# A change to a kernel

A Trainium2 kernel in raw Bass. Each change is traced through the code before it is run; then its result is given, and at the end why.

## The inputs

From the reference program:

~~~python
kernel_name = 'mk_gnn_resnorm_d4_gnn_r32_0ad430'
~~~

The reference program's inputs, by name, type and shape:

~~~text
x: float32 [3125, 128]
src: int32 [53125]
dst: int32 [53125]
edge_attr_20: float32 [53125, 20]
edge_attr_64: float32 [53125, 64]
edge_weight: float32 [53125]
L0_gnn_eps: float32 [4]
L0_gnn_W1: float32 [4, 32, 128]
L0_gnn_b1: float32 [4, 32]
L0_gnn_g1: float32 [4, 32]
L0_gnn_bt1: float32 [4, 32]
L0_gnn_W2: float32 [4, 32, 32]
L0_gnn_b2: float32 [4, 32]
L0_gnn_g2: float32 [4, 32]
L0_gnn_bt2: float32 [4, 32]
L0_gnn_W3: float32 [4, 128, 32]
L0_gnn_b3: float32 [4, 128]
L1_gnn_W1: float32 [128, 320]
L1_gnn_b1: float32 [128]
L1_gnn_W2: float32 [128, 128]
L1_gnn_b2: float32 [128]
L1_gnn_U1: float32 [128, 256]
L1_gnn_c1: float32 [128]
L1_gnn_U2: float32 [128, 128]
L1_gnn_c2: float32 [128]
L2_gnn_W1: float32 [3, 128, 256]
L2_gnn_W2: float32 [3, 256, 128]
L2_gnn_gamma: float32 [3, 256]
L2_gnn_beta: float32 [3, 256]
L2_gnn_t: float32 [3]
L3_gnn_W_in: float32 [128, 128]
L3_gnn_b_in: float32 [128]
L3_gnn_W_f: float32 [128, 20]
L3_gnn_b_f: float32 [128]
L3_gnn_W_out: float32 [128, 128]
L3_gnn_b_out: float32 [128]
~~~

## The kernel

This version passes the check below. Parts that the changes do not touch are left out, as marked.

~~~python
import numpy as np
import concourse.bass as bass
import concourse.mybir as mybir
from contextlib import ExitStack
F32, BF16, F16 = mybir.dt.float32, mybir.dt.bfloat16, mybir.dt.float16
I32, I16 = mybir.dt.int32, mybir.dt.int16
ALU = mybir.AluOpType
ACT = mybir.ActivationFunctionType
AX = mybir.AxisListType
N = 3125
E = 53125
D = 128
P = 125
NT = N // P
NC = E // P
# ... lines 16 to 18 left out
NW = (N + WN - 1) // WN
# ... lines 20 to 34 left out
ROW = 24
# ... lines 36 to 43 left out
EW, PAIR = 128, 2
PAIRS = -(-E // (PAIR * EW))
TP = PAIRS // 2
MW = 64
MT = -(-N // MW)
VISITS = PAIRS + MT - 1
KB, RING, LAG = 3, 4, 2
EDGE_VISITS, SLOTS, DEPTH = PAIRS + NT - 1, 8, 4
assert PAIRS == 2 * TP and VISITS == 256 and EDGE_VISITS % 8 == 0 and N - (MT - 1) * MW < MW
RW = 6
class Steps:
    def __init__(self, eng, sem, base=0, apart=False):
        self.eng, self.sem, self.base, self.n, self.apart = eng, sem, base, 0, apart
# ... lines 57 to 62 left out
class Words:
    def __init__(self, region, at=0, end=None):
        self.region, self.at, self.end = region, at, end or region.shape[1]
    def __call__(self, rows, cols, dt=F32):
        words = cols if dt in (F32, I32) else (cols + 1) // 2
        ap = self.region[:, self.at:self.at + words]
        self.at += words
        assert self.at <= self.end, (self.at, self.end)
        return (ap if dt == F32 else ap.bitcast(dt))[0:rows, 0:cols]
def build(nc, a, out):
    ctx = ExitStack()
    with ctx, nc.allow_non_contiguous_dma(reason="small columns"):
# ... lines 75 to 90 left out
        pay = ctx.enter_context(nc.sbuf_tensor("pay", [P, 2 * SC * ROW], F32))
        ps = ctx.enter_context(nc.psum_tensor("ps", [128, 8, 512], F32))
# ... lines 93 to 95 left out
        edge_rows = nc.dram_tensor("edge_rows", (PAIR * PAIRS * EW, ROW), F32, kind="Internal").ap()
# ... lines 97 to 121 left out
def prepare(G, keep):
    nc, a, sem, work, ranges, ident, ps = (G[k] for k in ("nc", "a", "sem", "work", "ranges", "ident", "ps"))
# ... lines 124 to 133 left out
    place, earlier, chosen, hot = ([o_(P, n, dt) for _ in range(2)] for n, dt in (
        (NC + 1, F32), (NC + 1, F32), (NC, F32), (NC, BF16)))
# ... lines 136 to 147 left out
    before, rest = w_(P, P, BF16), w_(P, P, BF16)
# ... lines 149 to 157 left out
    with nc.Block() as block:
# ... lines 159 to 235 left out
        def _(eng):
# ... lines 237 to 249 left out
            lo3, up3 = (x.unsqueeze(2).to_broadcast([CR, NKEY, CJ]) for x in (lo, up))
            mn3, mx3 = (cmm[:, k * CJ:(k + 1) * CJ].unsqueeze(1).to_broadcast([CR, NKEY, CJ]) for k in (0, 1))
            id3, rv3 = (x.unsqueeze(1).to_broadcast([CR, NKEY, CJ]) for x in (chunk_id, chunk_rev))
# ... lines 253 to 281 left out
            step(eng.tensor_tensor(g3, chunk_id.unsqueeze(2).to_broadcast([CR, CJ, NW]),
                                   reach.unsqueeze(1).to_broadcast([CR, CJ, NW]), ALU.is_gt))
            step(eng.tensor_reduce(of_win, g3, axis=AX.X, op=ALU.add))
            step(eng.tensor_tensor(gx, win_id.unsqueeze(1).to_broadcast([CR, CJ, NW + 1]),
                                   of_win.unsqueeze(2).to_broadcast([CR, CJ, NW + 1]), ALU.is_equal))
            step(eng.tensor_tensor(hx, gx, ahead.unsqueeze(1).to_broadcast([CR, CJ, NW + 1]), ALU.mult))
# ... lines 288 to 300 left out
            for b, h in MOVES:
                eng.tensor_tensor(key_v[:, h * HALF:(h + 1) * HALF].rearrange("p (v w) -> p v w", w=NW),
                                  ps[0:P, b, 0:HALF].rearrange("p (v w) -> p v w", w=NW),
                                  base_w.unsqueeze(1).to_broadcast([P, F // 2, NW]), ALU.subtract)
# ... lines 305 to 309 left out
            def hots(k, h):
                eng.tensor_scalar(hot[k], hi, bin_id[:, bass.ds(h, 1)], None, ALU.is_equal).then_inc(s_hot, 1)
# ... lines 312 to 323 left out
            hots(0, 0)
            hots(1, 1)
            scan(0, 0)
            with eng.Fori(1, NB // 2) as i:
                hots(0, i * 2)
                scan(1, nc.s_assert_within(i * 2 - 1, 1, NB - 1))
                hots(1, i * 2 + 1)
# ... lines 331 to 333 left out
            floor_div(hi, pos_f, EW)
            step(eng.scalar_tensor_tensor(pos_f, hi, -float(EW), pos_f, ALU.mult, ALU.add))
            eng.scalar_tensor_tensor(place_i, pos_f, float(PAIR * PAIRS), hi, ALU.mult, ALU.add)
def adjacency(G, keep):
    nc, sem, work, ps, adj_all, adj, places, over_d = (
        G[k] for k in ("nc", "sem", "work", "ps", "adj_all", "adj", "places", "over_d"))
# ... lines 340 to 359 left out
    with nc.Block() as block:
# ... lines 361 to 373 left out
        def _(eng):
            eng.wait_ge(s_const, 4)
            def body(g, parity, n):
                for k in range(n):
                    eng.wait_ge(s_used, g * GV + k * F + F)
                    at = low3[:, :, bass.ds(g * WG + k, 1)]
                    eng.tensor_tensor(lows[k].rearrange("p (v c) -> p v c", c=P),
                                      low_iota.unsqueeze(1).to_broadcast([P, F, P]), at.to_broadcast([P, F, P]),
# ... lines 382 to 389 left out
            with eng.Fori(0, count) as i:
                word = eng.value_load(over[0:1, bass.ds(i, 1)], min_val=0, max_val=(NC << 8) + NW - 1)
                c, w = nc.s_assert_within(word >> 8, 0, NC), nc.s_assert_within(word & 255, 0, NW - 1)
# ... lines 393 to 434 left out
def gin(G):
    nc, a, sem, small, ident, ps, adj, T = (G[k] for k in ("nc", "a", "sem", "small", "ident", "ps", "adj", "T"))
# ... lines 437 to 449 left out
    X, S, zb, h = T[1], T[2], T[3][0:GH, :], T[2][0:GH, :]
# ... lines 451 to 459 left out
    with nc.Block() as block:
        @block.sync
        def _(eng):
            for dst, src in ((T[0], a["x"]), (w1, a["gin_w1"]), (w2, a["gin_w2"]), (w3, a["gin_w3"]),
                             (b3, a["gin_b3"]),
                             (eps, a["gin_eps"].rearrange("(o l) -> o l", o=1).to_broadcast([D, GL]))):
# ... lines 466 to 594 left out
def layernorm(G, save_degree=False, fetch=None):
    nc, sem, small, ident, ps, T, deg_row = (G[k] for k in ("nc", "sem", "small", "ident", "ps", "T", "deg_row"))
# ... lines 597 to 605 left out
    with nc.Block() as block:
# ... lines 607 to 632 left out
        def _(eng):
# ... lines 634 to 643 left out
            for g, tiles in groups:
                for i, s in enumerate(tiles):
                    ins = eng.matmul(ps[:, g, i * P:(i + 1) * P], inv[:, s:s + 1].to_broadcast([P, D]),
# ... lines 647 to 658 left out
def edge_mlp(G):
    nc, a, sem, work, small, ident, ps, T, p_rows, deg_row, x_kept, pay = (
        G[k] for k in ("nc", "a", "sem", "work", "small", "ident", "ps", "T", "p_rows", "deg_row", "x_kept", "pay"))
# ... lines 662 to 666 left out
    gathered, dst_f = l_(EW, RING * PAIR * D), l_(EW, PAIR * PAIRS)
    rows = [l_(EW, PAIR * D) for _ in range(2)]
    kmat = [l_(128, PAIR * EW) for _ in range(KB)]
    tile_v = l_(EW, VISITS)
    node, iota = l_(MW, 1), l_(EW, MW)
# ... lines 672 to 680 left out
    passed = h_(TP, 2 * VISITS, BF16)
    s_ = Words(small)
    src_i = s_(EW, PAIR * PAIRS, I32)
    hot_all = s_(EW, 2 * PAIR * MW)
# ... lines 685 to 687 left out
    iota_v = s_(TP, VISITS)
# ... lines 689 to 691 left out
    last, group_id = s_(TP, 2, I32), s_(TP, 2)
    last_f = last.bitcast(F32)
    one16 = s_(TP, EW, BF16)
    PROD = [ps[0:EW, b, 0:PAIR * D] for b in range(2)]
    SUM = [ps[:, 4 + b, 0:MW] for b in range(2)]
    PASSED = ps[0:EW, 3, 0:VISITS]
# ... lines 698 to 705 left out
    s_km = [sem(f"edges_loaded_{b}") for b in range(KB)]
# ... lines 707 to 710 left out
    def visits_of(eng, v, n):
        at = visit[0:1, max(v, 0):min(v + n, VISITS)]
        _, words = nc.values_load_multi_w_load_instructions(
            at, engines=[eng.engine], min_val=0, max_val=(MT - 1) * 512 + PAIR * (PAIRS - 1),
            skip_runtime_bounds_check_because="each word is made of a pair below PAIRS and a tile below the tile count")
        return dict(zip(range(max(v, 0), min(v + n, VISITS)), words))
    WITHIN = "both parts of a visit's word are bounded by the way the table is made"
    def column_of(word):
        return nc.s_assert_within(word & 511, 0, PAIR * (PAIRS - 1), skip_runtime_bounds_check_because=WITHIN)
    def slot_of(word, slots):
        return nc.s_assert_within(word & (PAIR * (slots - 1)), 0, PAIR * (slots - 1),
                                  skip_runtime_bounds_check_because=WITHIN)
    def tile_of(word):
        return nc.s_assert_within(word >> 9, 0, MT - 1, skip_runtime_bounds_check_because=WITHIN)
    with nc.Block() as block:
        @block.sync
        def _(eng):
            e3 = a["dst_all"][0:PAIR * EW * PAIRS].rearrange("(g e) -> g e", e=PAIR * EW)[:, PAIR * EW - 1:PAIR * EW]
# ... lines 729 to 734 left out
            eng.dma_start(b1, a["mlp_b1"].rearrange("(o c) -> o c", o=1).to_broadcast([MW, D])).then_inc(s_b1, 16)
# ... lines 736 to 744 left out
            eng.dma_start(qw3[FE:128, 0:HELD, :],
                          a["mlp_w1e"].unsqueeze(1).to_broadcast([FE, HELD, D])).then_inc(s_late, 16)
            eng.wait_ge(s_tab, 1)
            for v in range(VISITS):
                if v % 8 == 0:
                    words = visits_of(eng, v, 8)
                c, b = column_of(words[v]), v % KB
                if v >= KB:
                    eng.wait_ge(s_prod, v - KB + 1)
                eng.dma_start(kmat[b][0:MW, :].bitcast(I32),
                              a["dst_all"].rearrange("(o e) -> o e", o=1)[:, bass.ds(c * EW, PAIR * EW)]
                              .to_broadcast([MW, PAIR * EW])).then_inc(s_km[b], 16)
                eng.dma_start(kmat[b][MW:128, :],
                              a["edge_attr_64"][:, bass.ds(c * EW, PAIR * EW)]).then_inc(s_km[b], 16)
        @block.gpsimd
        def _(eng):
            imprecise = dict(allow_small_or_imprecise_dtypes=True)
            eng.iota(group_id, pattern=[[1, 2]], base=0, channel_multiplier=2, **imprecise).then_inc(s_const, 1)
            eng.iota(iota_v, pattern=[[1, VISITS]], base=0, channel_multiplier=0, **imprecise).then_inc(s_const, 1)
            eng.memset(one16, 1.0).then_inc(s_const, 1)
            eng.memset(qw3[0:MW, MT - 1, :], 0.0).then_inc(s_qw, 1)
            eng.wait_ge(s_qrow, NQ)
            eng.wait_ge(s_kept, 16)
            eng.iota(node, pattern=[[0, 1]], base=0, channel_multiplier=1, **imprecise).then_inc(s_place, 1)
            eng.iota(iota, pattern=[[1, MW]], base=0, channel_multiplier=0, **imprecise).then_inc(s_place, 1)
            eng.iota(tile_v, pattern=[[1, VISITS]], base=0, channel_multiplier=0, **imprecise).then_inc(s_place, 1)
            eng.wait_ge(s_src, 16)
            eng.wait_ge(s_tab, 1)
            eng.wait_ge(s_prow, 16 * NGR)
            for g in range(PAIRS + LAG):
                if g < PAIRS:
                    if g >= RING:
                        n = eng.value_load(done[0:1, g - RING:g - RING + 1], min_val=1, max_val=VISITS)
                        eng.wait_ge(s_add, nc.s_assert_within(n, 1, VISITS))
                        eng.nop(nofuse=True)
                    for k in range(PAIR):
                        at = (g % RING * PAIR + k) * D
                        c = g * PAIR + k
                        eng.indirect_dma_start(gathered[:, at:at + D], None, p_rows[:, :],
                                               bass.IndirectOffsetOnAxis(ap=src_i[:, c:c + 1], axis=0)
                                               ).then_inc(s_g[g % RING], 16)
                if g >= LAG:
                    eng.wait_ge(s_g[(g - LAG) % RING], 16 * PAIR * ((g - LAG) // RING + 1))
                    eng.nop(nofuse=True).then_inc(s_gd, 1)
        @block.vector
        def _(eng):
            step = Steps(eng, s_t)
            def tiles_of(out):
                step(eng.tensor_scalar(out, out, 1.0 / MW, 0.5 / MW - 0.5, ALU.mult, ALU.add))
                step(eng.tensor_scalar(out, out, MAGIC, -MAGIC, ALU.add, ALU.add))
            eng.wait_ge(s_last, 32)
            eng.wait_ge(s_const, 3)
            step(eng.tensor_copy(last_f, last))
            tiles_of(last_f)
            step(eng.tensor_tensor(last_f, last_f, group_id, ALU.add))
            for j in range(2):
                ins = eng.tensor_scalar(passed[:, j * VISITS:(j + 1) * VISITS], iota_v, last_f[:, j:j + 1], None,
                                        ALU.is_gt)
            ins.then_inc(s_pass, 1)
            step(eng.tensor_copy(done_f, done))
            tiles_of(done_f)
            step(eng.scalar_tensor_tensor(done_f, iota_v[0:1, 0:PAIRS], 1.0, done_f, ALU.add, ALU.add))
            step(eng.tensor_copy(done, done_f))
            eng.wait_ge(s_count, 1)
            step(eng.tensor_scalar(iota_v[0:1, :], iota_v[0:1, :], 512.0, None, ALU.mult))
            eng.scalar_tensor_tensor(visit, PASSED[0:1, :], PAIR - 512.0, iota_v[0:1, :],
                                     ALU.mult, ALU.add).then_inc(s_tab, 1)
            eng.wait_ge(s_b1, 16)
            eng.wait_ge(s_qw, 1)
            for n, (g, tiles) in enumerate(quads):
                w0, n_w, tall = tiles[0], len(tiles), min(MW, N - tiles[0] * MW)
                eng.wait_ge(s_qrow, n + 1)
                if w0 == 0:
                    eng.wait_ge(s_kept, 16)
                eng.tensor_tensor(qw3[0:tall, w0:w0 + n_w, :],
                                  ps[0:tall, 4 + g % 4, 0:n_w * D].rearrange("p (s c) -> p s c", c=D),
                                  b1[0:tall, :].unsqueeze(1).to_broadcast([tall, n_w, D]), ALU.add).then_inc(s_q, 1)
            eng.wait_ge(s_dst, 16)
            eng.tensor_copy(dst_f, dst_f.bitcast(I32)).then_inc(s_f, 1)
            eng.wait_ge(s_prow, 16 * NGR)
            eng.memset(R, 0.0).then_inc(s_clear, 1)
            eng.wait_ge(s_place, 3)
            eng.wait_ge(s_tab, 1)
            eng.wait_ge(s_f, 1)
            step(eng.tensor_tensor(tile_v, tile_v, PASSED, ALU.subtract))
# ... lines 830 to 840 stand in the diff
                    ins = eng.tensor_scalar(hot[v % 2][:, k * MW:(k + 1) * MW], iota, tile_v[:, v:v + 1],
                                            dst_f[:, bass.ds(c + k, 1)], ALU.add, ALU.is_equal)
                ins.then_inc(s_hot, 1)
            def add(v, word):
                eng.wait_ge(s_gd, nc.s_assert_within((word & 511) >> 1, 0, PAIRS - 1,
                                                     skip_runtime_bounds_check_because=WITHIN) + 1)
                eng.wait_ge(s_prod, v + 1)
                if v >= 2:
                    eng.wait_ge(s_tot, v - 1)
                eng.nop(nofuse=True)
                eng.tensor_tensor(rows[v % 2], PROD[v % 2], gathered[:, bass.ds(slot_of(word, RING) * D, PAIR * D)],
                                  ALU.add).then_inc(s_add, 1)
            def collect(v, word):
                eng.wait_ge(s_tot, v + 1)
                if v:
                    eng.wait_ge(s_r, v)
# ... lines 857 to 872 stand in the diff
            eng.dma_start(x_kept[:, :], x).then_inc(s_kept, 16)
            eng.dma_start(qw3[FE:128, HELD:MT, :],
                          a["mlp_w1e"].unsqueeze(1).to_broadcast([FE, MT - HELD, D])).then_inc(s_w1e, 16)
            for n, (g, tiles) in enumerate(groups):
                eng.wait_ge(s_rows, n + 1)
                eng.activation(stage[g], ps[0:P, g % 4, 0:len(tiles) * D], ACT.Copy).then_inc(s_p, 1)
            for v in range(VISITS):
                eng.wait_ge(s_add, v + 1)
                eng.activation(rows[v % 2], rows[v % 2], ACT.Relu).then_inc(s_relu, 1)
        @block.tensor
        def _(eng):
            eng.wait_ge(s_w, 32)
            for n, (g, tiles) in enumerate(groups):
                if n >= 4:
                    eng.wait_ge(s_p, n - 3)
                for i, s in enumerate(tiles):
                    ins = eng.matmul(ps[0:P, g % 4, i * D:(i + 1) * D], x[:, s * P:(s + 1) * P], wa, start=True, stop=True)
                ins.then_inc(s_rows, 1)
            for n, (g, tiles) in enumerate(quads):
                if n >= 4:
                    eng.wait_ge(s_q, n - 3)
                if n == 3:
                    eng.wait_ge(s_p, NGR)
                    eng.wait_ge(s_pass, 1)
                    for j in range(2):
                        tall = TP - j
                        ins = eng.matmul(PASSED, one16[0:tall, :], passed[0:tall, j * VISITS:(j + 1) * VISITS],
                                         start=j == 0, stop=j == 1)
                    ins.then_inc(s_count, 1)
                for i, w in enumerate(tiles):
                    tall = min(MW, N - w * MW)
                    ins = eng.matmul(ps[0:tall, 4 + g % 4, i * D:(i + 1) * D], x[:, w * MW:w * MW + tall], wb,
                                     start=True, stop=True)
                ins.then_inc(s_qrow, 1)
            eng.wait_ge(s_q, NQ)
            eng.wait_ge(s_w1e, 16)
            eng.wait_ge(s_late, 16)
            eng.wait_ge(s_tab, 1)
            eng.nop(nofuse=True)
            def products(v, word):
                b, w = v % KB, tile_of(word)
                eng.wait_ge(s_ht, v + 1)
                if v >= 2:
                    eng.wait_ge(s_add, v - 1)
                for k in range(PAIR):
                    ins = eng.matmul(PROD[v % 2][:, k * D:(k + 1) * D], kmat[b][:, k * EW:(k + 1) * EW],
                                     qw[:, bass.ds(w * D, D)], start=True, stop=True)
                ins.then_inc(s_prod, 1)
            def total(v):
                eng.wait_ge(s_hot, v + 1)
                eng.wait_ge(s_relu, v + 1)
                if v >= 2:
                    eng.wait_ge(s_r, v - 1)
                for k in range(PAIR):
# ... lines 927 to 939 stand in the diff
    b2, c1, c2 = n_(1, D), n_(D, 1), n_(D, 1)
    deg, agg, out = T[1][0:1, :], T[1], T[1]
    s_load, s_back, s_m, s_mo = (sem(n) for n in ("weights_loaded", "x_back", "messages_ready", "messages_read_out"))
    s_u, s_uo, s_o = sem("hidden_ready"), sem("hidden_read_out"), sem("update_ready")
    with nc.Block() as block:
        @block.sync
        def _(eng):
            for dst, src in ((w2, a["mlp_w2"]), (u1a, a["mlp_u1a"]), (u1b, a["mlp_u1b"]), (u2, a["mlp_u2"]),
                             (b2, a["mlp_b2"].rearrange("(o c) -> o c", o=1)), (deg, deg_row),
                             (c1, a["mlp_c1"].rearrange("(c o) -> c o", o=1)),
                             (c2, a["mlp_c2"].rearrange("(c o) -> c o", o=1))):
                eng.dma_start(dst, src).then_inc(s_load, 16)
            eng.dma_start(x, x_kept[:, :]).then_inc(s_back, 16)
        @block.tensor
        def _(eng):
            eng.wait_ge(s_load, 128)
            for j, c0, cw in PIECES:
                eng.matmul(ps[:, j, 0:cw], w2, R[:, c0:c0 + cw], start=True, stop=False)
                eng.matmul(ps[:, j, 0:cw], b2, deg[:, c0:c0 + cw], start=False, stop=True).then_inc(s_m, 1)
            eng.wait_ge(s_back, 16)
            for j, c0, cw in PIECES:
                eng.wait_ge(s_mo, j + 1)
                eng.matmul(ps[:, j, 0:cw], u1b, agg[:, c0:c0 + cw], start=True, stop=False)
                eng.matmul(ps[:, j, 0:cw], u1a, x[:, c0:c0 + cw], start=False, stop=True).then_inc(s_u, 1)
            for j, c0, cw in PIECES:
                eng.wait_ge(s_uo, j + 1)
                eng.matmul(ps[:, j, 0:cw], u2, R[:, c0:c0 + cw], start=True, stop=True).then_inc(s_o, 1)
        @block.vector
        def _(eng):
            for j, c0, cw in PIECES:
                eng.wait_ge(s_m, j + 1)
                eng.tensor_copy(agg[:, c0:c0 + cw], ps[:, j, 0:cw]).then_inc(s_mo, 1)
            for j, c0, cw in PIECES:
                eng.wait_ge(s_o, j + 1)
                eng.tensor_scalar(out[:, c0:c0 + cw], ps[:, j, 0:cw], c2, None, ALU.add)
        @block.scalar
        def _(eng):
            for j, c0, cw in PIECES:
                eng.wait_ge(s_u, j + 1)
                eng.activation(R[:, c0:c0 + cw], ps[:, j, 0:cw], ACT.Relu, bias=c1).then_inc(s_uo, 1)
def genconv(G):
    nc, a, sem, small, ranges, ident, ps, adj, T, x_kept = (
        G[k] for k in ("nc", "a", "sem", "small", "ranges", "ident", "ps", "adj", "T", "x_kept"))
    pay, places, edge_rows = G["pay"], G["places"], G["edge_rows"]
    acc, x, z, den = T
    h1 = [T[2], T[3]]
    w2 = T[0][:, 0:2 * D].rearrange("p (k c) -> p k c", k=2)
    s_ = Words(small)
    parts = [s_(P, 3 * D, BF16) for _ in range(2)]
    e = [s_(D, P) for _ in range(2)]
    m, rest = s_(D, P), s_(P, D)
    w1 = s_(D, AH)
    vec = s_(D, 4)
    t_all = s_(D, AL)
    logits, eps_t = s_(D, 2), s_(D, 1)
    ext, lim, spread, top = s_(D, 2), s_(D, 2), s_(D, 1), s_(D, 1)
    shift_s, t_l, before_f, steps_f = s_(D, 1), s_(D, 1), s_(1, 1), s_(1, 1)
    stats, mv, sd, scale, shift, tmp, epsc = (s_(D, n) for n in (6 * NP, 2, 1, 2, 2, 1, 1))
    greatest, shift_z = s_(D, NP), s_(D, 1)
    place = s_(P, 2 * SC, I32)
    spare = s_(PAIR * PAIRS * EW - E, ROW)
    pay3 = pay[:, :].rearrange("p (k f) -> p k f", f=ROW)
    SETS = range(2)
    TURNS = NC // (2 * SC)
    EACH = TURNS // AL
# ... lines 1005 to 1031 left out
    with nc.Block() as block:
        @block.sync
        def _(eng):
            eng.dma_start(t_all, a["agg_t"].rearrange("(o l) -> o l", o=1).to_broadcast([D, AL])).then_inc(s_t, 16)
            eng.dma_start(x_kept[:, :], T[0]).then_inc(s_saved, 16)
            eng.wait_ge(s_spare, 2)
            eng.dma_start(edge_rows.rearrange("(p c) f -> p c f", p=EW)[E % EW:EW, PAIR * PAIRS - 1, :],
# ... lines 1039 to 1059 left out
        def _(eng):
            def scatter(q, b, n=SC):
                eng.wait_ge(s_pay[b], q * 32 + 32)
                eng.nop(nofuse=True)
                for k in range(b * SC, b * SC + n):
                    eng.indirect_dma_start(edge_rows[:, :], bass.IndirectOffsetOnAxis(ap=place[:, k:k + 1], axis=0),
                                           pay[:, k * ROW:(k + 1) * ROW], None).then_inc(s_sc[b], 16)
# ... lines 1067 to 1082 left out
        def _(eng):
# ... lines 1084 to 1087 left out
            eng.memset(spare.bitcast(I32)[:, SRC_C:ROW], N - 1).then_inc(s_spare, 1)
# ... lines 1089 to 1308 left out
                                ins.then_inc(s_used, 1)
                        transpose(0, 0)
                        def both(s, k, first, last):
                            if not last:
                                transpose(s + 1, 1 - k)
                            products(s, k, first, last)
                        tiles(eng, both)
                for k in range(2):
                    for j, c0, cw in PIECES:
                        if k == 0:
                            eng.wait_ge(s_h, l * NP + j + 1)
                            if j == 0:
                                eng.wait_ge(s_w1, l * 32 + 32)
                        else:
                            eng.wait_ge(s_h1o, l * (2 * NP) + j + 1)
                        eng.matmul(ps[:, j, 0:cw], w1[:, k * D:(k + 1) * D], x[:, c0:c0 + cw],
                                   start=True, stop=True).then_inc(s_h1, 1)
                eng.wait_ge(s_w2, l * 16 + 16)
                for j, c0, cw in PIECES:
                    eng.wait_ge(s_r1, l * (2 * NP) + 2 * j + 2)
                    eng.matmul(ps[:, j, 0:cw], w2[:, 0, :], h1[0][:, c0:c0 + cw], start=True, stop=False)
                    eng.matmul(ps[:, j, 0:cw], w2[:, 1, :], h1[1][:, c0:c0 + cw], start=False,
                               stop=True).then_inc(s_x, 1)
                eng.wait_ge(s_xa, (l + 1) * len(ACT_P) + 1)
                eng.wait_ge(s_xv, (l + 1) * len(DVE_P) + 1)
                eng.nop(nofuse=True).then_inc(s_fin, 1)
def interaction_store(G):
    free = Words(G["adj_words"])
    rows_t = free(EW, PAIR * PAIRS * ROW)
    last, done = free(TP, 2, I32), free(1, PAIRS, I32)
    w_in, b_in, w_out, b_out = free(D, D), free(EW, D), free(D, D), free(D, 1)
    return dict(free=free, rows_t=rows_t, last=last, done=done, w_in=w_in, b_in=b_in, w_out=w_out, b_out=b_out)
def fetch_rows(G, store, eng, queue, signal):
    a, edge_rows = G["a"], G["edge_rows"]
    er = edge_rows.rearrange("(p c) f -> p (c f)", p=EW)
    half = PAIR * PAIRS * ROW // 2
    if queue == 0:
        ends = edge_rows.rearrange("(p g k) f -> p g k f", g=PAIRS, k=PAIR)[EW - 1, :, PAIR - 1, SRC_C:SRC_C + 1].bitcast(I32)
        eng.dma_start(store["w_in"], a["int_w_in"]).then_inc(signal, 16)
        eng.dma_start(store["b_in"], a["int_b_in"].rearrange("(o c) -> o c", o=1).to_broadcast([EW, D])).then_inc(signal, 16)
        eng.dma_start(store["last"], ends.rearrange("(p j) o -> p (j o)", j=2)).then_inc(signal, 16)
        eng.dma_start(store["done"], ends.rearrange("g o -> o g")).then_inc(signal, 16)
        eng.dma_start(store["w_out"], a["int_w_out"]).then_inc(signal, 16)
        eng.dma_start(store["b_out"], a["int_b_out"].rearrange("(c o) -> c o", o=1)).then_inc(signal, 16)
    at = queue * half
    eng.dma_start(store["rows_t"][:, at:at + half], er[:, at:at + half]).then_inc(signal, 16)
def interaction(G, store):
    nc, a, sem, work, small, ident, ps, T = (
        G[k] for k in ("nc", "a", "sem", "work", "small", "ident", "ps", "T"))
    h_rows = G["h_rows"]
    x, S = T[0], T[2]
    free, rows_t, last, done, w_in, b_in, w_out, b_out = (store[k] for k in (
        "free", "rows_t", "last", "done", "w_in", "b_in", "w_out", "b_out"))
    row3 = rows_t.rearrange("p (c f) -> p c f", f=ROW)
    row3_i = rows_t.bitcast(I32).rearrange("p (c f) -> p c f", f=ROW)
    last_f, done_f = last.bitcast(F32), done.bitcast(F32)
    groups = [(g, range(4 * g, min(NT, 4 * g + 4))) for g in range((NT + 3) // 4)]
    NGR = len(groups)
    stage = [free(P, 4 * D) for _ in groups]
    gathered = free(EW, SLOTS * PAIR * D)
    soft, msg, hot = ([free(EW, PAIR * n) for _ in range(DEPTH)] for n in (D, D, P))
    attr_t = [free(PAIR * ROW, EW) for _ in range(DEPTH)]
    attr = [free(EW, PAIR * ROW) for _ in range(DEPTH)]
    iota, tile_v, w_f = free(EW, P), free(EW, EDGE_VISITS), free(PAIR * ROW, PAIR * D)
    group_id, one16, passed, iota_v = free(TP, 2), free(TP, EW, BF16), free(TP, 2 * EDGE_VISITS, BF16), free(TP, EDGE_VISITS)
# ... lines 1374 to 1380 stand in the diff
    s_const, s_wz, s_load, s_half = sem("constants_ready"), sem("weights_zeroed"), sem("weights_loaded"), sem("half_ready")
    s_rows, s_h, s_hrow = sem("rows_ready"), sem("h_read_out"), sem("h_rows_written")
    s_t, s_pass, s_count, s_tab, s_clear, s_one = (sem(n) for n in (
        "table_step", "passed_ready", "passed_counted", "visits_ready", "sums_cleared", "rows_completed"))
    s_g = [sem(f"rows_gathered_{b}") for b in range(SLOTS)]
    s_av = [sem(f"attributes_copied_{b}") for b in range(DEPTH)]
    s_gd, s_tr, s_at, s_prod, s_abs, s_exp, s_ln, s_sp, s_msg, s_hot, s_tot, s_r = (sem(n) for n in (
        "groups_gathered", "transposed", "attributes_ready", "filter_product", "magnitude_ready", "exp_ready",
        "log_ready", "softplus_ready", "message_ready", "hots_ready", "pair_summed", "tile_added"))
    A_MAX = 40.0
    def visits_of(eng, v, n):
        at = visit[0:1, max(v, 0):min(v + n, EDGE_VISITS)]
        _, words = nc.values_load_multi_w_load_instructions(
            at, engines=[eng.engine], min_val=0, max_val=(NT - 1) * 512 + PAIR * (PAIRS - 1),
            skip_runtime_bounds_check_because="each word is made of a pair below PAIRS and a tile below the tile count")
        return dict(zip(range(max(v, 0), min(v + n, EDGE_VISITS)), words))
    WITHIN = "both parts of a visit's word are bounded by the way the table is made"
    def column_of(word):
        return nc.s_assert_within(word & 511, 0, PAIR * (PAIRS - 1), skip_runtime_bounds_check_because=WITHIN)
    def slot_of(word, slots):
        return nc.s_assert_within(word & (PAIR * (slots - 1)), 0, PAIR * (slots - 1),
                                  skip_runtime_bounds_check_because=WITHIN)
    def tile_of(word):
        return nc.s_assert_within(word >> 9, 0, NT - 1, skip_runtime_bounds_check_because=WITHIN)
    with nc.Block() as block:
        @block.sync
        def _(eng):
            h_view = h_rows.rearrange("(s p) c -> p s c", p=P)
            for g, tiles in groups[0::2]:
                eng.wait_ge(s_h, g + 1)
                eng.dma_start(h_view[:, tiles[0]:tiles[-1] + 1, :],
                              stage[g][:, 0:len(tiles) * D].rearrange("p (s c) -> p s c", c=D)).then_inc(s_hrow, 16)
            eng.wait_ge(s_hrow, 16 * NGR)
            eng.wait_ge(s_one, 2)
            eng.wait_ge(s_tab, 1)
            for v in range(EDGE_VISITS):
                if v % 8 == 0:
                    words = visits_of(eng, v, 8)
                if v >= DEPTH:
                    eng.wait_ge(s_tr, v - DEPTH + 1)
                eng.dma_start(attr[v % DEPTH], rows_t[:, bass.ds(column_of(words[v]) * ROW, PAIR * ROW)]
                              ).then_inc(s_av[v % DEPTH], 16)
        @block.gpsimd
        def _(eng):
            imprecise = dict(allow_small_or_imprecise_dtypes=True)
            eng.iota(group_id, pattern=[[1, 2]], base=0, channel_multiplier=2, **imprecise).then_inc(s_const, 1)
            eng.iota(iota_v, pattern=[[1, EDGE_VISITS]], base=0, channel_multiplier=0, **imprecise).then_inc(s_const, 1)
            eng.memset(one16, 1.0).then_inc(s_const, 1)
            eng.memset(w_f, 0.0).then_inc(s_wz, 1)
            eng.iota(tile_v, pattern=[[1, EDGE_VISITS]], base=0, channel_multiplier=0, **imprecise).then_inc(s_const, 1)
            eng.iota(iota, pattern=[[1, P]], base=0, channel_multiplier=0, **imprecise).then_inc(s_const, 1)
            eng.memset(S, 0.0).then_inc(s_clear, 1)
            eng.wait_ge(s_tab, 1)
            eng.wait_ge(s_hrow, 16 * NGR)
            for g in range(PAIRS + LAG):
                if g < PAIRS:
                    if g >= SLOTS:
                        n = eng.value_load(done[0:1, g - SLOTS:g - SLOTS + 1], min_val=1, max_val=EDGE_VISITS)
                        eng.wait_ge(s_msg, nc.s_assert_within(n, 1, EDGE_VISITS))
                        eng.nop(nofuse=True)
                    for k in range(PAIR):
                        at = (g % SLOTS * PAIR + k) * D
                        c = g * PAIR + k
                        eng.indirect_dma_start(gathered[:, at:at + D], None, h_rows[:, :],
                                               bass.IndirectOffsetOnAxis(ap=row3_i[:, c, DST_C:DST_C + 1], axis=0)
                                               ).then_inc(s_g[g % SLOTS], 16)
# ... lines 1447 to 1450 left out
        def _(eng):
# ... lines 1452 to 1456 left out
            for g, tiles in groups:
                n = len(tiles)
                eng.wait_ge(s_rows, g + 1)
                eng.tensor_tensor(stage[g][:, 0:n * D].rearrange("p (s c) -> p s c", c=D),
                                  ps[0:P, g % 4, 0:n * D].rearrange("p (s c) -> p s c", c=D),
                                  b_in[0:P, :].unsqueeze(1).to_broadcast([P, n, D]), ALU.add).then_inc(s_h, 1)
# ... lines 1463 to 1485 left out
            def hots(v, word):
                c = column_of(word)
                if v >= DEPTH:
                    eng.wait_ge(s_tot, v - DEPTH + 1)
                for k in range(PAIR):
                    ins = eng.tensor_scalar(hot[v % DEPTH][:, k * P:(k + 1) * P], iota, tile_v[:, v:v + 1],
                                            rows_t[:, bass.ds((c + k) * ROW + SRC_C, 1)], ALU.add, ALU.is_equal)
                ins.then_inc(s_hot, 1)
            def message(v, word):
                b, c, at = v % DEPTH, column_of(word), slot_of(word, SLOTS)
# ... lines 1496 to 1498 left out
                eng.wait_ge(s_gd, nc.s_assert_within((word & 511) >> 1, 0, PAIRS - 1,
                                                     skip_runtime_bounds_check_because=WITHIN) + 1)
                eng.nop(nofuse=True)
                for k in range(PAIR):
                    ins = eng.scalar_tensor_tensor(msg[b][:, k * D:(k + 1) * D], soft[b][:, k * D:(k + 1) * D],
                                                   rows_t[:, bass.ds((c + k) * ROW + RCUT_C, 1)],
                                                   gathered[:, bass.ds((at + k) * D, D)], ALU.mult, ALU.mult)
                ins.then_inc(s_msg, 1)
            def collect(v, word):
# ... lines 1508 to 1510 left out
                r = S[:, bass.ds(tile_of(word) * P, P)]
                eng.tensor_tensor(r, r, SUM[v % 2], ALU.add).then_inc(s_r, 1)
            words = {}
            for v in range(EDGE_VISITS):
                if v % 8 == 0:
                    words = {k: words[k] for k in words if k >= v - 2}
                    words.update(visits_of(eng, v, 8))
                hots(v, words[v])
                message(v, words[v])
                if v >= 2:
                    collect(v - 2, words[v - 2])
            for v in (EDGE_VISITS - 2, EDGE_VISITS - 1):
                collect(v, words[v])
        @block.scalar
        def _(eng):
# ... lines 1526 to 1530 left out
            eng.wait_ge(s_wz, 1)
            for k in range(PAIR):
                cols = w_f[:, k * D:(k + 1) * D]
                eng.dma_start(cols[k * ROW:k * ROW + FR, :], a["int_w_f"]).then_inc(s_load, 16)
                eng.dma_start(cols[k * ROW + FR:k * ROW + FR + 1, :],
                              a["int_b_f"].rearrange("(o c) -> o c", o=1)).then_inc(s_load, 16)
            eng.preload_act_table_set("natural_log_exp_and_others")
            eng.wait_ge(s_half, 1)
            def attributes(v):
                eng.wait_ge(s_tr, v + 1)
                if v >= DEPTH:
                    eng.wait_ge(s_prod, v - DEPTH + 1)
                eng.activation(attr_t[v % DEPTH], TR[v % 2], ACT.Copy).then_inc(s_at, 1)
            def logs(v):
                b = v % DEPTH
                eng.wait_ge(s_prod, v + 1)
                if v >= DEPTH:
                    eng.wait_ge(s_msg, v - DEPTH + 1)
                eng.activation(soft[b], PROD[b], ACT.Abs).then_inc(s_abs, 1)
                eng.wait_ge(s_abs, v + 1)
                eng.activation(soft[b], soft[b], ACT.Exp, scale=-1.0).then_inc(s_exp, 1)
                eng.wait_ge(s_exp, v + 1)
                eng.activation(soft[b], soft[b], ACT.Ln, bias=half[0:EW, :], scale=0.5).then_inc(s_ln, 1)
            attributes(0)
            attributes(1)
            logs(0)
            for v in range(EDGE_VISITS):
                if v + 2 < EDGE_VISITS:
                    attributes(v + 2)
                if v + 1 < EDGE_VISITS:
                    logs(v + 1)
        @block.tensor
        def _(eng):
            for g, tiles in groups:
                if g >= 4:
                    eng.wait_ge(s_h, g - 3)
                for i, s in enumerate(tiles):
                    ins = eng.matmul(ps[0:P, g % 4, i * D:(i + 1) * D], x[:, s * P:(s + 1) * P], w_in,
                                     start=True, stop=True)
                ins.then_inc(s_rows, 1)
            eng.wait_ge(s_pass, 1)
            for j in range(2):
                tall = TP - j
                ins = eng.matmul(PASSED, one16[0:tall, :], passed[0:tall, j * EDGE_VISITS:(j + 1) * EDGE_VISITS],
                                 start=j == 0, stop=j == 1)
            ins.then_inc(s_count, 1)
            eng.wait_ge(s_h, NGR)
            eng.wait_ge(s_tab, 1)
            eng.wait_ge(s_load, 32 * PAIR)
            def front(v):
                eng.wait_ge(s_av[v % DEPTH], 16 * (v // DEPTH + 1))
                if v >= 2:
                    eng.wait_ge(s_at, v - 1)
                eng.transpose(TR[v % 2], attr[v % DEPTH], ident[0:EW, 0:EW]).then_inc(s_tr, 1)
            def product(v):
                eng.wait_ge(s_at, v + 1)
                if v >= DEPTH:
                    eng.wait_ge(s_sp, v - DEPTH + 1)
                eng.matmul(PROD[v % DEPTH], attr_t[v % DEPTH], w_f, start=True, stop=True).then_inc(s_prod, 1)
            def total(v):
                b = v % DEPTH
                eng.wait_ge(s_hot, v + 1)
                eng.wait_ge(s_msg, v + 1)
                if v >= 2:
                    eng.wait_ge(s_r, v - 1)
                for k in range(PAIR):
# ... lines 1597 to 1610 stand in the diff
    s_o, s_e, s_m, s_l, s_b = (sem(n) for n in ("output_product", "exp_ready", "product_bounded", "log_ready",
                                                "bias_ready"))
    b_low, e = s_(D, 1), T[1]
    with nc.Block() as block:
        @block.tensor
        def _(eng):
            for j, c0, cw in PIECES:
                eng.matmul(ps[:, j, 0:cw], w_out, S[:, c0:c0 + cw], start=True, stop=True).then_inc(s_o, 1)
        @block.scalar
        def _(eng):
            for j, c0, cw in PIECES:
                eng.wait_ge(s_m, j + 1)
                eng.activation(e[:, c0:c0 + cw], e[:, c0:c0 + cw], ACT.Exp).then_inc(s_e, 1)
            for j, c0, cw in PIECES:
                eng.wait_ge(s_e, j + 1)
                eng.activation(e[:, c0:c0 + cw], e[:, c0:c0 + cw], ACT.Ln, bias=half, scale=0.5).then_inc(s_l, 1)
        @block.vector
        def _(eng):
            eng.tensor_scalar(b_low, b_out, -LOG2, None, ALU.add).then_inc(s_b, 1)
            for j, c0, cw in PIECES:
                eng.wait_ge(s_o, j + 1)
                eng.tensor_scalar(e[:, c0:c0 + cw], ps[:, j, 0:cw], b_out, A_MAX, ALU.add, ALU.min).then_inc(s_m, 1)
            eng.wait_ge(s_b, 1)
            for j, c0, cw in PIECES:
                eng.wait_ge(s_l, j + 1)
                eng.scalar_tensor_tensor(e[:, c0:c0 + cw], ps[:, j, 0:cw], b_low, e[:, c0:c0 + cw],
                                         ALU.add, ALU.max)
def store(G):
    nc, sem, T, out = G["nc"], G["sem"], G["T"], G["out"]
    s_out = sem("stored")
    with nc.Block() as block:
        @block.sync
        def _(eng):
            eng.dma_start(out[:, :], T[0]).then_inc(s_out, 16)
            eng.wait_ge(s_out, 16)
def layout(inputs):
    i = {k: np.asarray(v) for k, v in inputs.items()}
    cols = lambda v: v.reshape(NC, P).T
    over = PAIRS * PAIR * EW - E
    spare = lambda v: np.concatenate([v, np.zeros((v.shape[0], over), v.dtype)], axis=1)
    src_all = np.concatenate([i["src"], np.zeros(over, np.int32)]).astype(np.int32)
    dst_all = np.concatenate([i["dst"], np.full(over, N, np.int32)]).astype(np.int32)
    bits = lambda v: v.astype(np.int32, copy=False).view(np.float32)[:, None]
    w = i["edge_weight"][:, None]
    pay = np.concatenate([i["edge_attr_20"], np.zeros_like(w), w, bits(i["dst"]), bits(i["src"])], axis=1)
    r = dict(x=i["x"].T, src=i["src"], dst=i["dst"], src_cols=cols(i["src"]), dst_cols=cols(i["dst"]),
             src_all=src_all.reshape(-1, EW).T, dst_cols_all=dst_all.reshape(-1, EW).T, dst_all=dst_all,
             edge_pay=pay, edge_attr_64=spare(i["edge_attr_64"].T),
             gin_w1=i["L0_gnn_W1"].transpose(2, 0, 1).reshape(D, GL * GH),
             gin_w2=i["L0_gnn_W2"].transpose(2, 0, 1).reshape(GH, GL * GH),
             gin_w3=i["L0_gnn_W3"].transpose(2, 0, 1).reshape(GH, GL * D),
             gin_b3=i["L0_gnn_b3"].T, gin_eps=i["L0_gnn_eps"])
    for n in ("b1", "g1", "bt1", "b2", "g2", "bt2"):
        r["gin_" + n] = i["L0_gnn_" + n].T
    w1, u1 = i["L1_gnn_W1"].T, i["L1_gnn_U1"].T
    r.update(mlp_w1a=w1[:D], mlp_w1b=w1[D:2 * D], mlp_w1e=w1[2 * D:], mlp_b1=i["L1_gnn_b1"],
             mlp_w2=i["L1_gnn_W2"].T, mlp_b2=i["L1_gnn_b2"], mlp_u1a=u1[:D], mlp_u1b=u1[D:],
             mlp_c1=i["L1_gnn_c1"], mlp_u2=i["L1_gnn_U2"].T, mlp_c2=i["L1_gnn_c2"])
    gb = np.stack([i["L2_gnn_gamma"].reshape(AL, 2, D), i["L2_gnn_beta"].reshape(AL, 2, D)], axis=1)
    r.update(agg_w1=i["L2_gnn_W1"].transpose(1, 0, 2).reshape(D, AL * AH),
             agg_w2=i["L2_gnn_W2"].reshape(AL * 2, D, D).transpose(1, 0, 2),
             agg_vec=gb.transpose(3, 0, 1, 2).reshape(D, AL * 4), agg_t=i["L2_gnn_t"])
    r.update(int_w_in=i["L3_gnn_W_in"].T, int_b_in=i["L3_gnn_b_in"], int_w_f=i["L3_gnn_W_f"].T,
             int_b_f=i["L3_gnn_b_f"], int_w_out=i["L3_gnn_W_out"].T, int_b_out=i["L3_gnn_b_out"])
    return {k: np.ascontiguousarray(v) for k, v in r.items()}
def kernel(**inputs):
# ... lines 1677 to 1686 left out
~~~

## The check

Each version is built for the chip and then run in the instruction-level simulator with its race detector on. The run must end, and the outputs must be finite and agree with the reference within bounds. A version can fail by a data race, a semaphore race, a deadlock, NaN or inf, wrong values, a read of memory that it has not written, or a refusal by the build. The simulator fills memory that was never written with NaN and refuses most reads of bytes that still belong to an earlier tile.

## Change 1, to the kernel above

~~~diff
--- before.py
+++ after.py
@@ -830,11 +830,13 @@
             step(eng.tensor_scalar(tile_v, tile_v, float(MW), None, ALU.mult))
             eng.nop(nofuse=True).then_inc(s_tab, 1)
             eng.wait_ge(s_clear, 1)
-            def hots(v, word):
-                b, c = v % KB, column_of(word)
+            def by_node(v):
+                b = v % KB
                 eng.wait_ge(s_km[b], 32 * (v // KB + 1))
                 eng.tensor_scalar(kmat[b][0:MW, :], kmat[b][0:MW, :].bitcast(I32), node[:, 0:1], tile_v[0:MW, v:v + 1],
                                   ALU.subtract, ALU.is_equal).then_inc(s_ht, 1)
+            def by_edge(v, word):
+                c = column_of(word)
                 if v >= 2:
                     eng.wait_ge(s_tot, v - 1)
                 for k in range(PAIR):
@@ -857,16 +859,19 @@
                 r = R[:, bass.ds(tile_of(word) * MW, MW)]
                 eng.tensor_tensor(r, r, SUM[v % 2], ALU.add).then_inc(s_r, 1)
             words = visits_of(eng, 0, 8)
-            hots(0, words[0])
+            by_node(0)
+            by_edge(0, words[0])
             for v in range(VISITS):
                 if v % 8 == 6 and v + 2 < VISITS:
                     words = {k: words[k] for k in words if k >= v - 1}
                     words.update(visits_of(eng, v + 2, 8))
                 if v + 1 < VISITS:
-                    hots(v + 1, words[v + 1])
+                    by_node(v + 1)
                 add(v, words[v])
                 if v:
                     collect(v - 1, words[v - 1])
+                if v + 1 < VISITS:
+                    by_edge(v + 1, words[v + 1])
             collect(VISITS - 1, words[VISITS - 1])
         @block.scalar
         def _(eng):
@@ -927,13 +932,18 @@
                     ins = eng.matmul(SUM[v % 2], rows[v % 2][:, k * D:(k + 1) * D], hot[v % 2][:, k * MW:(k + 1) * MW],
                                      start=k == 0, stop=k == PAIR - 1)
                 ins.then_inc(s_tot, 1)
+            def keep_clock(times=3):
+                for _ in range(times):
+                    eng.matmul(ps[0:EW, 7, :], one16, one16.unsqueeze(1).to_broadcast([TP, 4, EW]), start=True, stop=True)
             words = visits_of(eng, 0, 8)
             products(0, words[0])
+            keep_clock(24)
             for v in range(VISITS):
                 if v % 8 == 7 and v + 1 < VISITS:
                     words = visits_of(eng, v + 1, 8)
                 if v + 1 < VISITS:
                     products(v + 1, words[v + 1])
+                keep_clock()
                 total(v)
     n_ = Words(small)
     w2, u1a, u1b, u2 = (n_(D, D) for _ in range(4))
@@ -1374,7 +1384,7 @@
     visit = iota_v[0:1, :].bitcast(I32)
     s_ = Words(small)
     half = s_(D, 1)
-    TR = [ps[0:PAIR * ROW, b, 0:EW] for b in range(2)]
+    TR = [ps[0:PAIR * ROW, 0, b * EW:(b + 1) * EW] for b in range(2)]
     PROD = [ps[0:EW, 2 + b, 0:PAIR * D] for b in range(DEPTH)]
     SUM = [ps[:, 6 + b, 0:P] for b in range(2)]
     PASSED = ps[0:EW, 7, 0:EDGE_VISITS]
@@ -1597,14 +1607,19 @@
                     ins = eng.matmul(SUM[v % 2], msg[b][:, k * D:(k + 1) * D], hot[b][:, k * P:(k + 1) * P],
                                      start=k == 0, stop=k == PAIR - 1)
                 ins.then_inc(s_tot, 1)
+            def keep_clock(times=2):
+                for _ in range(times):
+                    eng.matmul(ps[0:EW, 1, 0:512], one16, one16.unsqueeze(1).to_broadcast([TP, 4, EW]), start=True, stop=True)
             front(0)
             front(1)
             product(0)
+            keep_clock(24)
             for v in range(EDGE_VISITS):
                 if v + 2 < EDGE_VISITS:
                     front(v + 2)
                 if v + 1 < EDGE_VISITS:
                     product(v + 1)
+                keep_clock()
                 if v:
                     total(v - 1)
             total(EDGE_VISITS - 1)
~~~

### Trace

1. Hunks in order.
 - edge_mlp vector: `hots` splits into `by_node(v)` (kmat, s_km, s_ht) and `by_edge(v, word)` (hot, dst_f, tile_v, s_tot, s_hot).
 - Vector loop: `by_node(v + 1)` comes before `add(v)`, and `by_edge(v + 1, ...)` moves after `collect(v - 1, ...)`.
 - edge_mlp tensor: `keep_clock` writes `ps[0:EW, 7, :]` from one16, 24 times and then 3 per visit, with no semaphore.
 - interaction: `TR` moves from banks 0 and 1 to columns 0:128 and 128:256 of bank 0.
 - interaction tensor: `keep_clock` writes `ps[0:EW, 1, 0:512]` from one16, 24 times and then 2 per visit.

2. Does the split close a cycle of waits? The sizes are PAIRS = ceil(53125/256) = 208, TP = 104, MT = 49, VISITS = 256.
 - Start: Vector does by_node(0) (s_ht 1), by_edge(0) (s_hot 1), by_node(1) (s_ht 2), then add(0), which waits s_prod >= 1. PE does products(0) on s_ht >= 1, the fillers, products(1) on s_ht >= 2, then total(0) on s_hot >= 1 and s_relu >= 1. add(0) feeds the Relu. Vector's by_edge(1) has no wait. All of it moves.
 - v = 1: by_node(2); add(1) waits s_prod >= 2, already issued; collect(0) waits s_tot >= 1, from total(0); by_edge(2) waits s_tot >= 1, already met. PE: products(2) needs s_ht >= 3 and s_add >= 1, then total(1) needs s_hot >= 2, given at the end of v = 0.
 - v = 100: by_node(101) needs the load of visit 101, for which sync waits s_prod >= 99, that is products(98). add(100) needs s_prod >= 101 and s_tot >= 99. collect(99) needs s_tot >= 100; total(99) needs s_hot >= 100, from by_edge(99) in iteration 98. by_edge(101) needs s_tot >= 100, met by then.
 - Last: v = 255 skips both halves; total(255) needs s_hot >= 256, given by by_edge(255) in iteration 254. No cycle.

3. Is a hot buffer overwritten early? by_edge(v + 1) writes `hot[(v + 1) % 2]`, last read by total(v - 1). Its `eng.wait_ge(s_tot, v - 1)`, with its own index v + 1, asks for s_tot >= v, which is total(v - 1) complete. This closes.

4. Do the words survive to the later use? At v = 6 the dictionary keeps k >= 5 and gains 8 to 15, and by_edge(7) uses words[7]. At v = 7 it uses words[8]. At v = 254, words[255] came with the load at v = 246. Every key exists. Both halves add no new register values beyond `column_of`, now computed later.

5. Does by_node keep its guard? `eng.wait_ge(s_km[b], 32 * (v // KB + 1))` stands in it. The buffer's earlier reader is covered through the sync queue's s_prod wait before the reload. tile_v and node are read first by by_node(0) at the same place in the order as in the old `hots(0, ...)`, behind the s_tab nop and the s_clear wait. Nothing new is read before its writer.

6. edge_mlp keep_clock: is the operand legal and live? one16 is [104, 128] bf16 in SBUF, so lhsT gives 128 output rows. The moving operand broadcasts to [104, 4, 128], 512 columns. The output is 512 fp32, exactly one bank. The output has one free dimension against the moving operand's two; the counts agree, and the Trainium skill does not say that their dimensions must match. one16 is written by the GpSimd memset under s_const; Vector waits s_const >= 3 before s_pass, and PE has waited s_pass and already used one16 for PASSED. The printed code does not write one16 afterwards in that block; `n_ = Words(small)` tensors load in the next block.

7. Who else touches bank 7 there? quads write 4 + g % 4, which includes bank 7, and Vector reads it before s_q. PE waits `eng.wait_ge(s_q, NQ)` ahead of the loop, so those reads are over. PROD uses 0 and 1, PASSED 3, SUM 4 and 5. Only PE touches bank 7 then, and the skill's TensorE page says matmuls start and complete in program order. start=True clears bits in bank 7 alone, so the open SUM groups in 4 and 5 keep theirs. Harmless.

8. interaction keep_clock in bank 1: stage groups used banks 0 to 3 through g % 4, and `eng.wait_ge(s_h, NGR)` stands before the loop. PROD has 2 to 5, SUM 6 and 7, PASSED 7. With TR moved away, bank 1 has PE as its only user. Here one16 is in `free`, waited for through s_pass. This is sound, and it shows why TR was moved.

9. TR in bank 0: TR[0] is [48, 128] at columns 0:128, TR[1] at 128:256. 256 fp32 columns fit in 2 KiB. No bytes are shared. Are accesses of the two halves by different engines ordered?
 - Writer: `eng.transpose(TR[v % 2], ...).then_inc(s_tr, 1)`, guarded by `if v >= 2: eng.wait_ge(s_at, v - 1)`.
 - Reader: attributes(v) waits s_tr >= v + 1 and runs `eng.activation(attr_t[v % DEPTH], TR[v % 2], ACT.Copy)`, raising s_at.
 - First trips: front(0) raises s_tr to 1, front(1) follows with only its s_av[1] wait. attributes(0) starts at s_tr >= 1 and reads bank 0, partitions 0 to 47. Nothing makes front(1) wait for attributes(0), nor attributes(0) wait for front(1).
 - v = 2: front(2) waits s_at >= 1, so attributes(0) is over, but attributes(1), released at s_tr >= 2, may be reading columns 128:256 as front(2) writes 0:128.
 - v = 100: front(100) waits s_at >= 99, attributes(0) to (98) done; attributes(99) needs s_tr >= 100, given by front(99). Again unordered with front(100).
 - Last: front(231), with EDGE_VISITS = 208 + 25 - 1 = 232, waits s_at >= 230; attributes(230) is free to overlap.

10. Could another wait order the pair? In iteration v PE does front(v + 2), then product(v + 1), which waits s_at >= v + 2, so attributes(v + 1) is over. So front(v + 3) in the next iteration is issued after attributes(v + 1), while attributes(v + 2) is still open. product(0) before the loop waits s_at >= 1 only. The wait on product lags by one, so step 9 stands: front(v + 1) and attributes(v) have no path between them in either direction.

11. Does disjointness of columns help? The skill's PSUM page says that a TensorE write and a ScalarE read in the same bank and 32-partition quadrant collide even at disjoint columns, with an error and wrong reads, and tells authors to guard by bank and quadrant instead of by address. Both halves lie on partitions 0 to 47, the same quadrants 0 and 1. With the old banks 0 and 1 this overlap was harmless; the waits were written for that layout.

12. Weighing: reordering and fillers trace clean. The fault is in interaction, an unordered PE write and ACT read in bank 0 from front(1)/attributes(0) onward, on 231 pairs. The values would agree byte by byte if collisions were ignored, so the remaining doubt is whether the detector looks at banks or only at bytes. The forecast is a PSUM bank conflict reported as a data race.

Verdict before the run: it fails with a data race (chance of passing: 24 in 100).

### Result

The version failed with a data race.

~~~text
PsumBankConflict: PSUM bank conflict (core 0): PE WRITE(ps) and the earlier Activation READ(ps) both use PSUM bank 0, partitions 0-31, and nothing orders them: the earlier instruction is Activation instruction #1063 and engine PE is only synchronized with Activation instructions through #1055.
Prior Instruction I-56946 : ACT Activation wait:S[transposed_2]>=1 out=[dt.float32@adj_set+19259:[[39070, 48], [1, 128]]] in=[dt.float32@ps_set:[[4096, 48], [1, 128]], 0, 1, 0] func=ActivationFunctionType.Copy  update:S[attributes_ready_1]++1
Current Instruction I-59296 :  PE Matmult wait:S[attributes_copied_1_1]>=16 out=[dt.float32@ps_set+128:[[4096, 48], [1, 128]]] in=[dt.float32@ident_set:[[128, 128], [1, 128]], dt.float32@adj_set+19819:[[39070, 128], [1, 48]]] start_tensor_calc=True stop_tensor_calc=True is_transpose=True tile_size=(128, 64) tile_position=(0, 0)  update:S[transposed_2]++1
~~~

## Trying a fix

Step 9 found this fault. PE I-59296, waiting `attributes_copied_1_1` >= 16 and writing `ps_set+128`, is front(1); Activation I-56946, waiting `transposed_2` >= 1, is attributes(0). With both `TR` halves in bank 0, front(v) must wait for attributes(v - 1), not attributes(v - 2).

~~~diff
--- before.py
+++ after.py
@@ -1590,6 +1590,6 @@
             def front(v):
                 eng.wait_ge(s_av[v % DEPTH], 16 * (v // DEPTH + 1))
-                if v >= 2:
-                    eng.wait_ge(s_at, v - 1)
+                if v >= 1:
+                    eng.wait_ge(s_at, v)
                 eng.transpose(TR[v % 2], attr[v % DEPTH], ident[0:EW, 0:EW]).then_inc(s_tr, 1)
             def product(v):
~~~

front(v) now follows attributes(v - 1), and attributes(v) already follows front(v) through `s_tr`, so all bank 0 accesses alternate. No cycle appears: product(v + 1), directly after front(v + 2), already waits for the same `s_at` count v + 2, and product(0) already asks for 1. Bank 1 keeps PE as its only user. The remaining doubt is a hidden fault in the interaction loop's fillers, which the run had not reached. Chance of passing: 91 in 100.

The patched version passed the check.

The run confirms that ordering front(v) after attributes(v - 1) clears the bank conflict and that no cycle follows; the patched version was not run on a chip. The patch cures the fault and keeps every part of the change. It gives up the overlap of front(v + 1) with attributes(v). Another place, not run, is the fillers: on partitions 64 to 127 of bank 1 they would leave `TR` its two banks.

## Why change 1 failed

The deciding rule is that a TensorE write and a ScalarE read need an order when they share a PSUM bank and a 32-partition quadrant, whatever their columns. It comes from the Trainium skill's PSUM page, which measured `PSUM_COLLISION` and wrong reads; on a chip the same is to be expected when the two overlap in time (not run). Before the change, separate banks protected the two slots, so only accesses to one and the same slot needed a wait between them.

The trace in hindsight. The forecast was right. Step 9 decided it, step 10 ruled out product's wait as a cover, and step 11 supplied the bank rule. Step 7 speaks of open `SUM` groups, but `total(v)` issues both matmuls of its group in a row, so no `SUM` group is open when a filler runs; its finding that the fillers do no harm stands.

The recount agrees: 208 pairs, 232 visits, and 231 pairs of front(v + 1) with attributes(v).

Step 8's cover for one16 through `s_pass` rests on left-out Vector lines of `interaction`. Step 12's doubt, whether the detector looks at banks or only at bytes, is settled: it looks at banks. The patched version keeps the edge_mlp split, both sets of fillers and the packed `TR`, so it passed with all that steps 2 to 8 cleared.

To carry over. When two PSUM slots are packed into one bank to free another, recheck each access to one slot against the accesses of other engines to the other slot: waits that lag by a slot were enough for separate banks, but accesses to disjoint columns of one bank and quadrant collide when they overlap in time.
